# A change to a kernel

A Trainium2 kernel in Tile for eight cores. Each change is traced through the code before it is run; then its result is given, and at the end why.

## The inputs

From the reference program:

~~~python
kernel_name = 'mk_adj_resnorm_d2_adj_r2_7188f0'
_drawn_inputs = setup_float32
def setup_float32(seed: int=0):
    np.random.seed(seed)
    _w = jnp.asarray
    def _rec_inputs():
        import jax
        import jax.numpy as jnp
        _gk = jax.random.key(0)
        x = -0.0002037 + 1 * jax.random.normal(jax.random.fold_in(_gk, 1), (5000, 128), jnp.float32)
        _a = jax.random.bernoulli(jax.random.fold_in(_gk, 2), 0.0032, (5000, 5000))
        _a = jnp.logical_or(_a, jnp.swapaxes(_a, -1, -2))
        _a = jnp.logical_or(_a, jnp.eye(5000, dtype=bool))
        _af = _a.astype(jnp.float32)
        adj = _af
        return (x, adj)
    x, adj = _rec_inputs()
    def _L0_gnn_setup():
        import jax, jax.numpy as jnp
        import numpy as np
        N = 5000
        F = 128
        C = 16
        AL = 0.1
        EPS = 1e-12
        key = jax.random.key(0)
        k1, k2, k3, k4 = jax.random.split(key, 4)
        A = (jax.random.uniform(k1, (N, N)) > 0.99).astype(jnp.float32)
        x = jax.random.normal(k2, (N, F), dtype=jnp.float32)
        h0 = jax.random.normal(k3, (N, F), dtype=jnp.float32)
        labels = jax.random.randint(k4, (N,), 0, C)
        y = jax.nn.one_hot(labels, C, dtype=jnp.float32)
        return {'input': x, 'A': A, 'h0': h0, 'y': y}
    _L0_gnn_all = _L0_gnn_setup()
    _L0_gnn_in = {k: v for k, v in _L0_gnn_all.items() if k in ('h0', 'y')}
    del _L0_gnn_all
    def _L1_gnn_setup():
        import jax, jax.numpy as jnp
        import numpy as np
        N = 3072
        HID = 128
        T = 350
        DENSITY = 0.05
        key = jax.random.key(0)
        k1, k2, k3, k4, k5, k6 = jax.random.split(key, 6)
        h = jax.random.normal(k1, (N, HID), dtype=jnp.float32)
        a = jax.random.uniform(k2, (N, N), dtype=jnp.float32)
        mask = jax.random.uniform(k3, (N, N)) < DENSITY
        adj = jnp.where(mask, a, 0.0)
        simlar = jax.random.normal(k4, (N, N), dtype=jnp.float32)
        s = 1.0 / np.sqrt(HID)
        W_proj = jax.random.uniform(k5, (HID, HID), minval=-s, maxval=s, dtype=jnp.float32)
        b_proj = jnp.zeros((HID,), dtype=jnp.float32)
        W_gcn = jax.random.uniform(k6, (HID, HID), minval=-s, maxval=s, dtype=jnp.float32)
        b_gcn = jnp.zeros((HID,), dtype=jnp.float32)
        return {'h': h, 'adj': adj, 'simlar': simlar, 'W_proj': W_proj, 'b_proj': b_proj, 'W_gcn': W_gcn, 'b_gcn': b_gcn}
    _L1_gnn_all = _L1_gnn_setup()
    _L1_gnn_in = {k: v for k, v in _L1_gnn_all.items() if k in ('W_proj', 'b_proj', 'W_gcn', 'b_gcn')}
    del _L1_gnn_all
    return {'x': x, 'adj': adj, 'L0_gnn_h0': _L0_gnn_in['h0'], 'L0_gnn_y': _L0_gnn_in['y'], 'L1_gnn_W_proj': _L1_gnn_in['W_proj'], 'L1_gnn_b_proj': _L1_gnn_in['b_proj'], 'L1_gnn_W_gcn': _L1_gnn_in['W_gcn'], 'L1_gnn_b_gcn': _L1_gnn_in['b_gcn']}
def setup_float32(seed=0):
    import zlib
    import numpy as np
    out = dict(_drawn_inputs(seed))
    spreads = {'L1_gnn_b_proj': (0.0, 0.1), 'L1_gnn_b_gcn': (0.0, 0.1)}
    factors = {}
    for name, (base, spread) in spreads.items():
        noise = np.random.default_rng([zlib.crc32(name.encode()), seed]).standard_normal(out[name].shape)
        drawn = base * np.exp(spread * noise) if base else spread * noise
        out[name] = jnp.asarray(drawn.astype(out[name].dtype))
    for name, factor in factors.items():
        out[name] = (out[name] * factor).astype(out[name].dtype)
    return out
def setup_inputs():
    return {k: jnp.asarray(v).astype(jnp.bfloat16) for k, v in setup_float32(0).items()}
~~~

## The kernel

This version passes the check below. Parts that the changes do not touch are left out, as marked.

~~~python
from contextlib import ExitStack
import numpy as np
from concourse import bass, mybir, tile
from concourse.kernels.custom_comms.mesh import tile_mesh_allgather_device
BF = mybir.dt.bfloat16
F16 = mybir.dt.float16
F32 = mybir.dt.float32
I32 = mybir.dt.int32
U16 = mybir.dt.uint16
Alu = mybir.AluOpType
Act = mybir.ActivationFunctionType
ET = mybir.EngineType
N = 5000
F = 128
C = 16
R = 8
S = 640
LAST = N - S
DUP = 7 * S - LAST
JB = 40
TOPK = 350.0
SCALE = 256.0
DIRECT = ()
GI = (256, 256, 128)
GS = ((0, 1), (2, 3), (4,))
CHUNKS = ((0, 0, 8), (0, 8, 8), (0, 16, 8), (0, 24, 16), (1, 0, 8), (1, 8, 8), (1, 16, 8), (1, 24, 16), (2, 0, 16), (2, 16, 24))
SP_LOADS = (
# ... lines 28 to 30 left out
UNITS = tuple((g, j, n) for g in range(2) for (j, n) in ((0, 8), (8, 8), (16, 8), (24, 8), (32, 8))) + (
    (2, 0, 16), (2, 16, 16), (2, 32, 8))
def input_shard_spec():
    return {}
ORDER = (
    -8, 0, 2, -2, 4, 6, 140, 48, 8, 144, -2, 10, 148, 23, 44, 12, 30, 152, 47, 42, -1, 172, 26, 156, 14, 18, 20, 174, 34, 160, 38, 16, 176, 178, 164,
    274, 52, 168, 40, 298, 180, 32, 56, 36, 182, 277, 280, 28, 184, 186, 288, -1, 278, 188, 190, 60, 290, 292, 282, 64, 284, 24, 296, 300, 194, 314,
    192, 324, 294, 306, 68, 196, 198, 309, 620, 724, 72, 622, 304, 200, 326, 202, -1, 340, 204, 206, 302, 350, 208, 342, 210, 328, 76, 318, 316, 212,
    214, 80, 618, 334, 322, 312, 352, 218, 348, 366, 84, 330, 220, 320, 88, 376, 379, 216, -1, 355, 356, 344, 368, 310, 222, 380, 360, 92, 226, 394,
    374, 96, 228, 358, 404, 396, 346, 224, 386, 389, 402, 420, 100, 230, 382, 104, 232, 234, 406, 424, 422, 236, 384, 238, 432, 430, 362, 108, 242,
    332, 446, 428, 112, 364, 456, 370, 434, 437, 448, 286, 450, 458, 452, 440, 390, 454, 411, 116, 415, 372, 413, 438, 392, 120, 426, 484, 482, 336,
    472, 508, 124, -2, 486, 338, 128, 511, 476, 512, 244, 490, 474, 398, 493, 240, 400, 488, 463, 478, 132, 624, 442, 626, 246, 628, 464, 250, 630,
    248, 480, 632, 536, 634, 498, 252, 636, 254, 136, -1, 518, 256, 258, 638, 502, 500, 260, 640, 504, 708, 642, 526, 262, 644, 264, 506, 590, 520,
    266, 528, 530, 646, 268, 515, 648, 270, 650, 532, 552, 496, 712, 516, 534, -1, 494, 652, 554, 556, 466, 654, 558, 578, 272, 560, 460, -1, 524,
    656, 582, 408, 580, 470, 584, 658, 586, 660, 468, 744, 662, 606, 738, 664, 726, 592, 444, 774, 666, 610, 616, 608, 416, 668, 596, 612, 670, 614,
    598, 680, 672, 768, 682, 674, 684, 600, 418, 676, 686, 750, 678, 762, 688, 716, 522, 690, 595, 756, 692, 538, 732, -1, 604, 694, 696, 602, 780,
    698, 564, 700, 798, 702, 562, 704, 588, 706, 545, 728, 720, 540, 543, 734, 547, 752, 571, 776, 566, 573, 548, 740, 569, 746, 804, 770, 550, 806,
    764, 758, 736, 576, 754, 748, 730, 742, 772, 574, 812, 778, 760, 766, 814, 784, 782, 816, 802, 800, 834, 790, 786, 818, 836, 820, 788, 838, 792,
    840, 822, 796, 842, 794, 808, 856, 824, 844, 810, 846, 858, 860, 862, 864, 866, 868, 828, 830, 850, 852, 872, 874)
class Plan:
    def __init__(self):
        self.tasks = []
    def add(self, name, engines, fn, *rest, **kw):
        self.tasks.append((list(engines), fn))
    def run(self, idle):
        for o in ORDER:
            if o < 0:
                for _ in range(-o):
                    idle("PE")
            else:
                engines, fn = self.tasks[o // 2]
                fn(engines[o % 2])
def col0(jb):
    return 128 * jb if jb < 35 else LAST + 128 * (jb - 35)
def kernel(tc, ins, outs):
    nc = tc.nc
    out = outs[0]
    x, adj, h0, y = ins["x"], ins["adj"], ins["L0_gnn_h0"], ins["L0_gnn_y"]
    wp, bp, wg, bg = (ins["L1_gnn_W_proj"], ins["L1_gnn_b_proj"], ins["L1_gnn_W_gcn"], ins["L1_gnn_b_gcn"])
    groups = [list(range(8))]
    mask_np = np.zeros((128, 8), dtype=np.float32)
    for q in range(8):
        mask_np[16 * q:16 * q + 16, q] = 1.0
    cst = nc.inline_tensor(np.concatenate([np.eye(128, dtype=np.float32), mask_np], axis=1), name="cst")
    def start_of(eng):
        pid = eng.partition_id()
        return (pid * S - (pid // 7) * DUP).with_bounds(min_val=0, max_val=LAST)
    sb_cm = tc.sbuf_pool(name="sb", bufs=1)
    wk_cm = tc.sbuf_pool(name="wk", bufs=2)
    acc_cm = tc.psum_pool(name="pacc", bufs=1)
    h_cm = tc.psum_pool(name="ph", bufs=1)
    with sb_cm as sb, wk_cm as wk, acc_cm as pa, h_cm as ph, ExitStack() as stack:
        stack.enter_context(tc.manual_schedule())
        A, AC, Fm = {}, {}, {}
        for (g, j0, n) in CHUNKS:
            t = sb.tile([128, n, GI[g]], BF, name=f"a{g}_{j0}")
            for (gg, j, m) in UNITS:
                if gg == g and j0 <= j < j0 + n:
                    A[g, j] = t[:, j - j0:j - j0 + m, :]
            AC[g, j0] = t
        for (g, j0, n) in UNITS:
            Fm[g, j0] = sb.tile([128, n, GI[g]], BF, name=f"f{g}_{j0}")
        xl = sb.tile([128, 5, F], BF, name="xl")
        h0l = sb.tile([128, 5, F], BF, name="h0l")
        xh = sb.tile([128, 5, F], F32, name="xh")
        x1 = sb.tile([128, 5, F], BF, name="x1")
        wpt = sb.tile([128, F], BF, name="wpt")
        wgt = sb.tile([128, F], BF, name="wgt")
        bpt = sb.tile([128, 1], BF, name="bpt")
        bgt = sb.tile([1, F], BF, name="bgt")
        every = [sb.tile([128, R, n, F], BF, name=f"every{g}") for g, n in enumerate((2, 2, 1))]
        mine = [sb.tile([128, n, F], BF, name=f"mine{g}") for g, n in enumerate((2, 2, 1))]
        o_my = [sb.tile([128, n, F], BF, name=f"o_my{g}") for g, n in enumerate((2, 2, 1))]
        fall = sb.tile([128, R, 5], BF, name="fall")
        flag = sb.tile([1, 1], I32, name="flag")
        o_all = [sb.tile([128, R, n, F], BF, name=f"o_all{g}") for g, n in enumerate((2, 2, 1))]
        cstt = sb.tile([128, 136], F32, name="cstt")
        ident = sb.tile([128, 128], BF, name="ident")
        zer = sb.tile([128, 512], BF, name="zer")
        onec = sb.tile([128, 1], BF, name="onec")
        one16 = sb.tile([128, 1], F16, name="one16")
        oner = sb.tile([1, 128], BF, name="oner")
        mhalf = sb.tile([128, 2], F32, name="mhalf")
        bpf = sb.tile([128, 1], F32, name="bpf")
        accA = pa.tile([128, 4, F], F32, name="accA")
        accB = pa.tile([128, 512], F32, name="accB")
        zA = pa.tile([128, 4, F], F32, name="zA")
        hp = ph.tile([128, 2, 256], F32, name="hp")
        def acc(s):
            return accA[:, s, :] if s < 4 else accB[:, 0:128]
        pm = stack.enter_context(tc.psum_pool(name="pm", bufs=2))
        st = start_of(nc.sync)
        stp = start_of(nc.gpsimd)
        with tc.sbuf_pool(name="s0", bufs=1) as s0:
            ypad = s0.tile([128, JB, C], BF, name="ypad")
            yloc = s0.tile([128, 5, C], BF, name="yloc")
            yrep = s0.tile([128, 5, 8, C], BF, name="yrep")
            xs = s0.tile([128, JB, F], BF, name="xs")
            YT = [s0.tile([128, n, 128], BF, name=f"YT{n}") for n in (1, 4)]
            mv0 = s0.tile([128, 8, 256], BF, name="mv0")
            mv12 = s0.tile([128, 8, 384], BF, name="mv12")
            MV = [mv0[:], mv12[:, :, 0:256], mv12[:, :, 256:384]]
            nc.scalar.dma_start(out=ypad[:, 0:8, :], in_=y[0:1024, :].rearrange("(k p) c -> p k c", p=128))
            nc.scalar.dma_start(out=cstt[:], in_=cst[:, :])
            nc.scalar.dma_start(out=ypad[:, 35:40, :], in_=y[LAST:N, :].rearrange("(k p) c -> p k c", p=128))
            nc.sync.dma_start(out=yloc[:], in_=y[bass.ds(st, S), :].rearrange("(k p) c -> p k c", p=128))
            nc.sync.dma_start(out=ypad[:, 8:35, :], in_=y[1024:4480, :].rearrange("(k p) c -> p k c", p=128))
            def load_small(i, _):
                if i < 4:
                    dst, src = ((xl, x), (h0l, h0))[i // 2]
                    if i % 2:
                        nc.gpsimd.dma_start(out=dst[:, 4, :], in_=src[bass.ds(stp + 512, 128), :])
                    else:
                        nc.gpsimd.dma_start(out=dst[:, 0:4, :].rearrange("p (g e) f -> p g e f", e=2),
                                          in_=src[bass.ds(stp, 512), :].rearrange("(g p e) f -> p g e f", g=2, e=2))
                else:
                    dst, src = ((wpt, wp[:, :]), (wgt, wg[:, :]), (bpt, bp[:, None]), (bgt, bg[None, :]))[i - 4]
                    nc.gpsimd.dma_start(out=dst[:], in_=src)
            def load_a(g, a, n):
                j0 = max(j for (gg, j, m) in CHUNKS if gg == g and j <= a)
                nc.sync.dma_start_transpose(out=AC[g, j0][:, a - j0:a - j0 + n, :],
                                            in_=adj[bass.ds(st + 256 * g, GI[g]), col0(a):col0(a) + 128 * n])
            def load_x(a, n):
                nc.sync.dma_start(out=xs[:, a:a + n, :], in_=x[col0(a):col0(a) + 128 * n, :].rearrange("(k p) f -> p k f", p=128))
            nc.vector.memset(zer[:], 0.0)
            nc.vector.memset(onec[:], 1.0)
            nc.vector.memset(oner[:], 1.0)
            nc.gpsimd.memset(one16[:], 1.0)
            nc.vector.memset(mhalf[:], -0.5)
            nc.tensor.matmul(accA[:], lhsT=zer[:, 0:128], rhs=zer[:], start=True, stop=True, skip_group_check=True)
            nc.tensor.matmul(accB[:], lhsT=zer[:, 0:128], rhs=zer[:], start=True, stop=True, skip_group_check=True)
            bt = {}
            pl = Plan()
            add = pl.add
            yT = s0.tile([128, S], BF, name="yT")
            def idle(e):
                nc.tensor.matmul(accB[:, 140:384], lhsT=zer[:, 0:128], rhs=zer[:, 0:244], start=False, stop=True, skip_group_check=True)
            def y_reps(e):
                bt["mp"] = mp = pm.tile([128, 1024], F32, name="mt")[:].bitcast(BF)[:, 0:S]
                for k in range(5):
                    nc.tensor.transpose(mp[:, 128 * k:128 * k + 128], yrep[:, k, :, :], ident[:])
            def y_blocks(e, h):
                n = (1, 4)[h]
                bt["ytp", h] = ytp = hp[:, 1, :].bitcast(BF)[:, 0:128 * n].rearrange("p (n c) -> p n c", n=n)
                for g in range(n):
                    nc.tensor.transpose(ytp[:, g, :], ypad[:, 8 * (g + h):8 * (g + h) + 8, :], ident[:])
            def make_mv(q, eng):
                if eng == "DVE":
                    nc.vector.tensor_scalar(mv0[:, q, :], yT[:, 0:256], cstt[:, 128 + q:129 + q], None, Alu.mult)
                else:
                    nc.scalar.activation(mv0[:, q, :], yT[:, 0:256], Act.Copy, scale=cstt[:, 128 + q:129 + q])
            def copy_mv(q, _):
                nc.sync.dma_start(out=mv12[16 * q:16 * q + 16, q, :], in_=yT[16 * q:16 * q + 16, 256:640])
            add("ident", {"DVE": .14}, lambda e: nc.vector.tensor_copy(ident[:], cstt[:, 0:128]), at=3.1, prio=-9)
            add("ytp0", {"PE": .1}, lambda e: y_blocks(e, 0), ["ident"], -9)
            add("YT0", {"ACT": .2}, lambda e: nc.scalar.copy(YT[0][:], bt["ytp", 0]), ["ytp0"], -9)
            add("yrep", {"DVE": .4}, lambda e: nc.vector.tensor_copy(yrep[:], yloc[:].unsqueeze(2).to_broadcast([128, 5, 8, C])), at=3.8, prio=-9)
            add("mp", {"PE": .5}, y_reps, ["ident", "yrep"], -9)
            add("yT", {"DVE": .4}, lambda e: nc.vector.tensor_copy(yT[:], bt["mp"]), ["mp"], -9)
            add("ytp", {"PE": .5}, lambda e: y_blocks(e, 1), ["ident", "YT0"], -9, at=5.6)
            add("YT", {"ACT": .5}, lambda e: nc.scalar.copy(YT[1][:], bt["ytp", 1]), ["ytp"], -9)
            for q in range(8):
                add(("mvc", q), {"DVE": .23}, lambda e, q=q: nc.vector.tensor_scalar(mv12[:, q, :], yT[:, 256:640], cstt[:, 128 + q:129 + q], None, Alu.mult), ["yT"], -9)
                add(("mv", q), {"DVE": .2, "ACT": .4}, lambda e, q=q: make_mv(q, e), ["yT"], -9)
            prev = None
            for li, (what, a, n) in enumerate(SP_LOADS):
                nxt = SP_LOADS[min(li + 1, len(SP_LOADS) - 1)][0]
                if what == "x":
                    c, fn, key = .182 * n, load_x, ("x", a)
                else:
                    c, fn, key = (.112 if what == 2 else .224) * n + (.105 if nxt == "x" else .36), (lambda j, m, g=what: load_a(g, j, m)), ("A", what, a)
                add(key, {"SP": c}, lambda e, fn=fn, a=a, n=n: fn(a, n), ([prev] if prev else []) + (["sx"] if key == ("x", 0) else []), lat=0.0, at=4.25)
                add(("got", key), {("dma", key): .95}, lambda e: None, [key], lat=0.0)
                prev = key
            for k in range(8):
                add(("s", k), {"Pool": .53}, lambda e, k=k: load_small(k, 1), ["ident"], -9, at=4.2 + .53 * k)
                add(("got", ("s", k)), {("dma", k): 5}, lambda e: None, [("s", k)], lat=0.0)
            add("sx", {"SP": 1.55}, lambda e: None, [("A", 0, 0)], lat=0.0)
            def got_a(g, j0, n):
                return [("got", ("A", w, a)) for w, a, m in SP_LOADS if w == g and a < j0 + n and a + m > j0]
            def got_x(j0, n):
                return [("got", ("x", a)) for w, a, m in SP_LOADS if w == "x" and a < j0 + n and a + m > j0]
            def mm_m(i, o):
                g, j0, n = UNITS[i]
                gi = GI[g]
                mt = pm.tile([128, 1024], F32, name="mt")
                for c in range(0, 1024, 512):
                    jb = j0 + (1024 * o + c) // gi
                    k = 512 // gi
                    nc.tensor.matmul(mt[:, c:c + 512], lhsT=YT[0][:, 0, :] if jb < 8 else YT[1][:, jb // 8 - 1, :], rhs=MV[g][:, jb % 8:jb % 8 + k, :], start=True, stop=True)
                bt["m", i, o] = mt
            def evac(i, o):
                if (i, "s") not in bt:
                    bt[i, "s"] = s0.tile([128, 2048], BF, name="ms", bufs=3)
                nc.scalar.copy(bt[i, "s"][:, 1024 * o:1024 * o + 1024], bt["m", i, o][:])
            def zero_dup(i, eng):
                g, j0, n = UNITS[i]
                if j0 + n == JB:
                    (nc.gpsimd if eng == "Pool" else nc.vector).memset(A[g, j0][0:DUP, 35 - j0, :], 0.0)
            def mul_direct(i, o):
                g, j0, n = UNITS[i]
                if o == 0:
                    bt[i, "b"] = (s0.tile([128, 2048], BF, name="b", bufs=4), s0.tile([128, 2048], BF, name="ab", bufs=2))
                nc.vector.tensor_tensor(bt[i, "b"][0][:, 1024 * o:1024 * o + 1024], bt["m", i, o][:],
                                        A[g, j0].rearrange("p j i -> p (j i)")[:, 1024 * o:1024 * o + 1024], Alu.mult)
            def mul(i):
                g, j0, n = UNITS[i]
                w = n * GI[g]
                b = s0.tile([128, 2048], BF, name="b", bufs=4)
                ab = s0.tile([128, 2048], BF, name="ab", bufs=2)
                nc.vector.tensor_tensor(b[:, 0:w], bt[i, "s"][:, 0:w], A[g, j0].rearrange("p j i -> p (j i)"), Alu.mult)
                bt[i, "b"] = (b, ab)
            def absb(i):
                w = UNITS[i][2] * GI[UNITS[i][0]]
                b, ab = bt[i, "b"]
                nc.vector.tensor_scalar(ab[:, 0:w].bitcast(U16), b[:, 0:w].bitcast(U16), 0x7FFF, None, Alu.bitwise_and)
            def bx(i, o):
                g, j0, n = UNITS[i]
                gi = GI[g]
                b = bt[i, "b"][0]
                for jj in range(n // 2 * o, n // 2 * o + n // 2):
                    jb = j0 + jj
                    for e, s in enumerate(GS[g]):
                        sl = slice(jj * gi + e, (jj + 1) * gi, len(GS[g]))
                        nc.tensor.matmul(acc(s), lhsT=b[:, sl], rhs=xs[:, jb, :], start=False, stop=(jb == JB - 1), skip_group_check=True)
            def rsum(i):
                g, j0, n = UNITS[i]
                gi = GI[g]
                ab = bt[i, "b"][1]
                for jj in range(n):
                    jb = j0 + jj
                    for e, s in enumerate(GS[g]):
                        sl = slice(jj * gi + e, (jj + 1) * gi, len(GS[g]))
                        nc.tensor.matmul(accB[:, 128 + s:129 + s], lhsT=ab[:, sl], rhs=onec[:], start=False, stop=(jb == JB - 1), skip_group_check=True)
            def relu(i):
                u = UNITS[i]
                nc.vector.tensor_scalar(Fm[u[0], u[1]][:], A[u[0], u[1]], 0.0, SCALE, Alu.max, Alu.mult)
            def quarter(i, h):
                u = UNITS[i]
                o = slice(u[2] // 4 * h, u[2] // 4 * h + u[2] // 4)
                return A[u[0], u[1]][:, o, :], Fm[u[0], u[1]][:, o, :]
            def sq(i, h, e):
                a, f = quarter(i, h)
                (nc.gpsimd if e == "Pool" else nc.vector).tensor_tensor(f, f, a, Alu.mult)
            def tanh(i, h):
                u = UNITS[i]
                f = Fm[u[0], u[1]]
                o = slice(u[2] // 2 * h, u[2] // 2 * h + u[2] // 2)
                nc.scalar.activation(f[:, o, :], f[:, o, :], Act.Tanh, scale=1.0 / SCALE)
            def count_mm(i):
                g, j0, n = UNITS[i]
                hv = Fm[g, j0].bitcast(F16)
                for jj in range(n):
                    for e, s in enumerate(GS[g]):
                        nc.tensor.matmul(accB[:, 133 + s:134 + s], lhsT=hv[:, jj, e::len(GS[g])], rhs=one16[:], start=False, stop=(j0 + jj == JB - 1), skip_group_check=True)
            def ln_bufs(n):
                return (wk.tile([128, n, 6], F32, name=f"bs{n}"), wk.tile([128, n, 2], F32, name=f"mv{n}"),
                        wk.tile([128, n], F32, name=f"ve{n}"), wk.tile([128, n], F32, name=f"rs{n}"))
            def ln_step(k, t, st_, n):
                bs, mv, ve, rs = st_
                if k == 0:
                    for e in range(n):
                        nc.vector.bn_stats(bs[:, e, :], t[:, e, :])
                elif k == 1:
                    for e in range(n):
                        nc.vector.bn_aggr(mv[:, e, :], bs[:, e, :])
                else:
                    nc.vector.tensor_scalar(ve[:], mv[:, :, 1], 1e-5, None, Alu.add)
            def add_ln(key, g, deps, prio):
                n = len(GS[g])
                prev = deps
                for k in range(3):
                    add((key, k), {"DVE": (.2 * n, .075 * n, .07)[k]}, lambda e, k=k: ln_step(k, bt[key][0], bt[key][1], n), prev, prio)
                    prev = [(key, k)]
                add((key, "pow"), {"Pool": .5 + .08 * n}, lambda e: ln_pow(bt[key][1], n), prev, prio)
            def ln_pow(st_, n):
                nc.gpsimd.tensor_tensor(st_[3][:], st_[2][:], mhalf[:, 0:n], Alu.pow)
            def ln_norm(t, n, dst, st, eng=None):
                _, mv, _, rs = st
                for e in range(n):
                    (nc.gpsimd if eng == "Pool" else nc.vector).tensor_scalar(dst(e), t[:, e, :], mv[:, e, 0:1], rs[:, e:e + 1], Alu.subtract, Alu.mult)
            def ln_pre(k):
                if k == 2:
                    nc.vector.tensor_copy(bpf[:], bpt[:])
                else:
                    sl = (slice(0, 4), slice(4, 5))[k]
                    nc.vector.scalar_tensor_tensor(xh[:, sl, :], h0l[:, sl, :], 0.1, xl[:, sl, :], Alu.mult, Alu.add)
            def ln_a(g, k):
                n = len(GS[g])
                s_ = GS[g][0]
                if k == 0:
                    bt[g, "rr"] = wk.tile([128, n], F32, name=f"rr{n}")
                    nc.vector.tensor_scalar(bt[g, "rr"][:], accB[:, 128 + s_:128 + s_ + n], 1e-12, 1.0 / 0.9, Alu.max, Alu.mult)
                elif k == 1:
                    nc.vector.reciprocal(bt[g, "rr"][:], bt[g, "rr"][:])
                else:
                    t = wk.tile([128, n, F], F32, name=f"t{n}")
                    bt["ln", g] = (t, ln_bufs(n))
                    for e in range(n):
                        nc.vector.scalar_tensor_tensor(t[:, e, :], acc(s_ + e), bt[g, "rr"][:, e:e + 1], xh[:, s_ + e, :], Alu.mult, Alu.add)
            def ln_b(g):
                t, st_ = bt["ln", g]
                ln_norm(t, len(GS[g]), lambda e: x1[:, GS[g][e], :], st_)
            def h_t(g):
                tp = hp[:, 1, :].bitcast(BF)[:, 0:256].rearrange("p (n c) -> p n c", n=2)
                for e in range(len(GS[g])):
                    nc.tensor.transpose(tp[:, e, :], x1[:, GS[g][e], :], ident[:])
                bt[g, "tp"] = tp
            def h_c(g, eng):
                n, gi = len(GS[g]), GI[g]
                bt[g, "x1T"] = wk.tile([128, 256], BF, name="x1T")
                (nc.scalar.copy if eng == "ACT" else nc.vector.tensor_copy)(bt[g, "x1T"][:, 0:gi].rearrange("f (p e) -> f e p", e=n), bt[g, "tp"][:, 0:n, :])
            def h_p(g):
                bt[g, "hg"] = hp[:, 0, :]
                nc.tensor.matmul(bt[g, "hg"][:, 0:GI[g]], lhsT=wpt[:], rhs=bt[g, "x1T"][:, 0:GI[g]], start=True, stop=True)
            def h_n(g):
                bt[g, "h"] = wk.tile([128, 256], BF, name="h1T")
                nc.scalar.activation(bt[g, "h"][:, 0:GI[g]], bt[g, "hg"][:, 0:GI[g]], Act.Tanh, bias=bpf[:])
            def h_g(g):
                bt[g, "gp"] = gp = hp[:, 1, :].rearrange("p (n f) -> p n f", n=2)
                for e in range(len(GS[g])):
                    nc.tensor.matmul(gp[:, e, :], lhsT=bt[g, "h"][:, 128 * e:128 * e + 128], rhs=wgt[:], start=True, stop=True)
            def h_m(g, eng):
                n = len(GS[g])
                (nc.scalar.copy if eng == "ACT" else nc.vector.tensor_copy)(mine[g][:], bt[g, "gp"][:, 0:n, :])
            nu = len(UNITS)
            half = {i: (0, 1) if UNITS[i][2] * GI[UNITS[i][0]] == 2048 else (0,) for i in range(nu)}
            tiles = [(i, o) for i in range(nu) for o in half[i]]
            for n_, (i, o) in enumerate(tiles):
                g = UNITS[i][0]
                add(("m", i, o), {"PE": .45}, lambda e, i=i, o=o: mm_m(i, o),
                    (["YT0"] if i == 0 else ["YT"]) + ([("mv", q) for q in range(4 * o, 4 * o + 4)] if i == 0 else [("mv", q) for q in range(8)] if g == 0 else [("mvc", q) for q in range(8)]) + ([("ev", *tiles[n_ - 2])] if n_ > 1 else []) + ([("m", *tiles[n_ - 1])] if n_ else []), i - .5)
                if i not in DIRECT:
                    before = [k for k in range(i) if k not in DIRECT]
                    add(("ev", i, o), {"ACT": .91}, lambda e, i=i, o=o: evac(i, o),
                        [("m", i, o)] + ([("mul", before[-3])] if len(before) > 2 else []), i)
            for i in range(nu):
                g, j0, n = UNITS[i]
                w = n * GI[g] / 2048
                rd = got_a(g, j0, n)
                if j0 + n == JB:
                    add(("z", i), {"Pool": .2, "DVE": .14}, lambda e, i=i: zero_dup(i, e), got_a(g, j0, n), i - 2)
                    rd = [("z", i)]
                add(("relu", i), {"DVE": .07 + .53 * w}, lambda e, i=i: relu(i), rd, i - .7)
                for h in range(4):
                    add(("sq", i, h), {"Pool": .05 + 1.06 * w, "DVE": .07 + .27 * w}, lambda e, i=i, h=h: sq(i, h, e), [("cm", i)], i)
                for h in range(2):
                    add(("th", i, h), {"ACT": .1 + .85 * w}, lambda e, i=i, h=h: tanh(i, h), [("sq", i, 2 * h), ("sq", i, 2 * h + 1)], 20 + i)
                room = rd + ([("mul", i - 1)] if i else []) + ([("bx", i - 4, 1)] if i > 3 else []) + ([("rs", i - 2)] if i > 1 else [])
                if i in DIRECT:
                    for o in half[i]:
                        add(("ev", i, o), {"DVE": 1.14}, lambda e, i=i, o=o: mul_direct(i, o), [("m", i, o)] + room, i)
                    add(("mul", i), {"nil": 0.0}, lambda e: None, [("ev", i, half[i][-1])], lat=0.0)
                else:
                    add(("mul", i), {"DVE": .07 + 1.07 * w}, lambda e, i=i: mul(i), [("ev", i, half[i][-1])] + room, i)
                add(("abs", i), {"DVE": .07 + .53 * w}, lambda e, i=i: absb(i), [("mul", i)], i)
                for h in range(2):
                    add(("bx", i, h), {"PE": .5 * w}, lambda e, i=i, h=h: bx(i, h), [("mul", i)] + ([("bx", i, 0)] if h else []) + got_x(j0 + n // 2 * h, n // 2), i)
                add(("rs", i), {"PE": .4 * w}, lambda e, i=i: rsum(i), [("abs", i)], i + .1)
                add(("cm", i), {"PE": .4 * w}, lambda e, i=i: count_mm(i), [("relu", i)], i - .6)
            add(("lnp", 0), {"DVE": .6}, lambda e: ln_pre(0), [("got", ("s", 0)), ("got", ("s", 2))], 4.9)
            add(("lnp", 1), {"DVE": .2}, lambda e: ln_pre(1), [("got", ("s", 1)), ("got", ("s", 3))], 10)
            add(("lnp", 2), {"DVE": .07}, lambda e: ln_pre(2), [("got", ("s", 6))], 5)
            for g in range(3):
                n = len(GS[g])
                last = max(i for i in range(nu) if UNITS[i][0] == g)
                prev = [(k, i) + ((1,) if k == "bx" else ()) for i in range(nu) if UNITS[i][0] == g for k in ("bx", "rs")] + [("lnp", g // 2), ("lnp", 2)]
                pr = (8.4, -10, -10)[g]
                for k in range(3):
# ... lines 400 to 411 left out
            def open_cc(e):
                cc_box.append(cc_stack.enter_context(tc.collective(replica_groups=groups, sems=7, shared_outs=[t[:] for t in (*every, *o_all, fall)])))
            def gather(i, dst, src, pat="R p k f -> S p R k f"):
                cc = cc_box[0]
                inc = cc.remote_dma_broadcast_einops(dst, src, remote_sem=cc.sems[i], repeat=pat)
                cc.wait_inc(cc.sems[i], inc, acquire=[dst])
            def zs(s):
                return zA[:, s, :] if s < 4 else accB[:, 384:512]
            def z_init(again=False):
                for s in range(5):
                    nc.tensor.matmul(zs(s), lhsT=oner[:], rhs=bgt[:], start=(s == 0 or (again and s == 4)), stop=False, skip_group_check=True)
            def z_mm(i, piece):
                g, j0, n = UNITS[i]
                for jj in range(n):
                    r, l = (j0 + jj) // 5, (j0 + jj) % 5
                    if l // 2 == piece:
                        for e, s in enumerate(GS[g]):
                            nc.tensor.matmul(zs(s), lhsT=Fm[g, j0][:, jj, e::len(GS[g])], rhs=every[piece][:, r, l % 2, :],
                                             start=False, stop=False, skip_group_check=True)
# ... lines 431 to 440 left out
            fgt = sb.tile([128, 5], BF, name="fgt")
            fs = sb.tile([1, 1], F32, name="fs")
            def flag_all(e):
                gather(6, fall[:], fgt[:], "R p k -> S p R k")
            def flag_mm(e):
                bt["fp"] = hp[0:1, 0, 0:5 * R]
                nc.tensor.matmul(bt["fp"], lhsT=onec[:], rhs=fall[:].rearrange("p r k -> p (r k)"), start=True, stop=True)
            def flag_sum(e):
                nc.vector.tensor_reduce(out=fs[:], in_=bt["fp"], op=Alu.add, axis=mybir.AxisListType.X)
                nc.vector.tensor_copy(flag[:], fs[:])
            def flag_my(e):
                nc.vector.tensor_scalar(fgt[:], accB[:, 133:138], TOPK, 0.5, Alu.is_le, Alu.is_lt)
# ... lines 453 to 457 left out
            def fin_a(g):
                n, b = len(GS[g]), GS[g][0]
                t2 = wk.tile([128, n, F], F32, name=f"t{n}")
                zz = zA[:, b:b + n, :] if g < 2 else accB[:, 384:512].rearrange("p (e f) -> p e f", e=1)
                nc.vector.scalar_tensor_tensor(t2[:], zz, 0.0, x1[:, b:b + n, :], Alu.max, Alu.add)
                bt["fin", g] = (t2, ln_bufs(n))
            def fin_b(g):
                n, b = len(GS[g]), GS[g][0]
                t2, st_ = bt["fin", g]
                ln_norm(t2, n, lambda e: o_my[g][:, e, :], st_)
            def store(g, q):
                n = len(GS[g])
                lo = DUP // 2 if g == 0 else 0
                if q == 0:
                    nc.sync.dma_start(out=o4[:, 256 * g:256 * g + GI[g], :].rearrange("r (p e) f -> p r e f", e=n), in_=o_all[g][:, 0:7, :, :])
                else:
                    nc.scalar.dma_start(out=out[LAST + 256 * g + lo * n:LAST + 256 * g + GI[g], :].rearrange("(p e) f -> p e f", e=n), in_=o_all[g][lo:, 7, :, :])
# ... lines 475 to 487 left out
        with tc.sbuf_pool(name="tl", bufs=1) as tl:
            fb = nc.values_load(flag[0:1, 0:1], min_val=0, max_val=S * R)
            with tc.If(fb > 0, preferred_fallthrough_block=False):
                filt = tl.tile([128, JB * 128], F32, name="filt")
                work = tl.tile([128, JB * 128], F32, name="work")
                raw = tl.tile([128, JB * 128], BF, name="raw")
                fT = tl.tile([128, 128], BF, name="fT")
                mx = tl.tile([128, 8], F32, name="mx")
# ... lines 496 to 533 left out
~~~

## The check

Each version is built for the chip and then run in the instruction-level simulator with its race detector on. The run must end, and the outputs must be finite and agree with the reference within bounds. A version can fail by a data race, a semaphore race, a deadlock, NaN or inf, wrong values, a read of memory that it has not written, or a refusal by the build. The simulator fills memory that was never written with NaN and refuses most reads of bytes that still belong to an earlier tile. Tile gives a tile its slot at its first write; tiles of one tag take their slots in the order in which the code first writes them, while other ready work may be reordered; a deadlock over slots is found when the kernel is built.

## Change 1, to the kernel above

~~~diff
--- before.py
+++ after.py
@@ -33,20 +33,20 @@
 def input_shard_spec():
     return {}
 ORDER = (
-    -8, 0, 2, -2, 4, 6, 140, 48, 8, 144, -2, 10, 148, 23, 44, 12, 30, 152, 47, 42, -1, 172, 26, 156, 14, 18, 20, 174, 34, 160, 38, 16, 176, 178, 164,
-    274, 52, 168, 40, 298, 180, 32, 56, 36, 182, 277, 280, 28, 184, 186, 288, -1, 278, 188, 190, 60, 290, 292, 282, 64, 284, 24, 296, 300, 194, 314,
-    192, 324, 294, 306, 68, 196, 198, 309, 620, 724, 72, 622, 304, 200, 326, 202, -1, 340, 204, 206, 302, 350, 208, 342, 210, 328, 76, 318, 316, 212,
-    214, 80, 618, 334, 322, 312, 352, 218, 348, 366, 84, 330, 220, 320, 88, 376, 379, 216, -1, 355, 356, 344, 368, 310, 222, 380, 360, 92, 226, 394,
-    374, 96, 228, 358, 404, 396, 346, 224, 386, 389, 402, 420, 100, 230, 382, 104, 232, 234, 406, 424, 422, 236, 384, 238, 432, 430, 362, 108, 242,
-    332, 446, 428, 112, 364, 456, 370, 434, 437, 448, 286, 450, 458, 452, 440, 390, 454, 411, 116, 415, 372, 413, 438, 392, 120, 426, 484, 482, 336,
-    472, 508, 124, -2, 486, 338, 128, 511, 476, 512, 244, 490, 474, 398, 493, 240, 400, 488, 463, 478, 132, 624, 442, 626, 246, 628, 464, 250, 630,
-    248, 480, 632, 536, 634, 498, 252, 636, 254, 136, -1, 518, 256, 258, 638, 502, 500, 260, 640, 504, 708, 642, 526, 262, 644, 264, 506, 590, 520,
-    266, 528, 530, 646, 268, 515, 648, 270, 650, 532, 552, 496, 712, 516, 534, -1, 494, 652, 554, 556, 466, 654, 558, 578, 272, 560, 460, -1, 524,
-    656, 582, 408, 580, 470, 584, 658, 586, 660, 468, 744, 662, 606, 738, 664, 726, 592, 444, 774, 666, 610, 616, 608, 416, 668, 596, 612, 670, 614,
-    598, 680, 672, 768, 682, 674, 684, 600, 418, 676, 686, 750, 678, 762, 688, 716, 522, 690, 595, 756, 692, 538, 732, -1, 604, 694, 696, 602, 780,
-    698, 564, 700, 798, 702, 562, 704, 588, 706, 545, 728, 720, 540, 543, 734, 547, 752, 571, 776, 566, 573, 548, 740, 569, 746, 804, 770, 550, 806,
-    764, 758, 736, 576, 754, 748, 730, 742, 772, 574, 812, 778, 760, 766, 814, 784, 782, 816, 802, 800, 834, 790, 786, 818, 836, 820, 788, 838, 792,
-    840, 822, 796, 842, 794, 808, 856, 824, 844, 810, 846, 858, 860, 862, 864, 866, 868, 828, 830, 850, 852, 872, 874)
+    -8, 0, 2, -2, 4, 6, 16, 8, -2, 10, 140, 142, 144, 20, 12, 24, 146, 240, -1, 264, 14, 254, -2, 246, 28, 148, 243, 32, 248, 150, 152, 266, 258, 256,
+    154, 156, 245, 290, 36, 158, 160, 280, 274, 262, 40, 162, 164, 269, 270, -1, 282, 166, 168, 292, 288, 272, 170, 306, 172, 44, 316, 174, 176, 298,
+    295, 48, -1, 301, 276, 308, 180, 296, 260, 52, 332, 178, 314, 56, 284, 344, 318, 250, 108, 184, 360, 342, 252, 286, 320, 60, 310, 346, 182, 64,
+    323, 370, 116, 334, 186, 188, 326, 362, 340, 304, 325, 192, 68, 349, 368, 386, 302, 312, 72, 124, -1, 190, 352, 388, 390, 372, 194, 76, 196, 398,
+    394, 80, 200, 424, 128, 396, 354, 202, 584, 392, 381, 336, 278, 412, 338, 84, 330, 422, 132, 88, 414, 416, 350, 198, 375, 420, 450, 92, 376, 356,
+    204, 438, 96, 208, 358, 476, 136, 474, 403, 364, 452, 459, 206, 478, 366, 440, 210, 100, 212, 112, 502, 214, 456, 216, 588, 504, 446, 590, 218,
+    220, 592, 454, 594, 448, 104, 382, 224, 596, 486, 442, 598, 460, 600, 464, 444, 602, 418, 462, 674, 604, 468, 222, 466, 606, 690, 480, 608, 472,
+    226, 492, 610, 228, 378, 470, 612, 557, 230, 494, 614, 496, 120, 616, 500, 384, 518, 678, 498, 482, 232, 618, 234, 236, 400, 620, 520, 522, 622,
+    526, 404, 544, 408, 524, 528, 238, 406, 624, 548, 626, 550, 628, 572, 630, 410, 698, 546, 576, 430, 488, 632, 552, 574, 578, 428, 634, 586, 328,
+    580, 636, 740, 646, 638, 648, 485, 692, 426, 640, 650, 490, 642, 652, 704, 644, 722, 654, 682, 434, 656, 716, 433, 658, 728, 507, 746, 510, 436,
+    660, 558, 662, 710, 664, 582, 512, 530, 666, 734, 668, 561, 670, 562, 554, 516, 672, 730, 533, 686, 508, 770, 724, 568, 706, 718, 534, 514, 700,
+    742, 694, 536, 540, 712, 748, 726, 702, 538, 720, 708, 714, 696, 732, 778, 750, 564, 542, 744, 738, 780, 736, 772, 566, 756, 800, 752, 570, 782,
+    762, 760, 784, 802, 786, 758, 804, 754, 806, 788, 764, 808, 768, 766, -1, 822, 790, 810, 774, 776, 812, 824, 826, 828, 830, 832, 834, 794, 796,
+    816, 818, 838, 840)
 class Plan:
     def __init__(self):
         self.tasks = []
@@ -68,10 +68,7 @@
     x, adj, h0, y = ins["x"], ins["adj"], ins["L0_gnn_h0"], ins["L0_gnn_y"]
     wp, bp, wg, bg = (ins["L1_gnn_W_proj"], ins["L1_gnn_b_proj"], ins["L1_gnn_W_gcn"], ins["L1_gnn_b_gcn"])
     groups = [list(range(8))]
-    mask_np = np.zeros((128, 8), dtype=np.float32)
-    for q in range(8):
-        mask_np[16 * q:16 * q + 16, q] = 1.0
-    cst = nc.inline_tensor(np.concatenate([np.eye(128, dtype=np.float32), mask_np], axis=1), name="cst")
+    cst = nc.inline_tensor(np.eye(128, dtype=np.float32), name="cst")
     def start_of(eng):
         pid = eng.partition_id()
         return (pid * S - (pid // 7) * DUP).with_bounds(min_val=0, max_val=LAST)
@@ -104,7 +101,7 @@
         fall = sb.tile([128, R, 5], BF, name="fall")
         flag = sb.tile([1, 1], I32, name="flag")
         o_all = [sb.tile([128, R, n, F], BF, name=f"o_all{g}") for g, n in enumerate((2, 2, 1))]
-        cstt = sb.tile([128, 136], F32, name="cstt")
+        cstt = sb.tile([128, 128], F32, name="cstt")
         ident = sb.tile([128, 128], BF, name="ident")
         zer = sb.tile([128, 512], BF, name="zer")
         onec = sb.tile([128, 1], BF, name="onec")
@@ -122,19 +119,16 @@
         st = start_of(nc.sync)
         stp = start_of(nc.gpsimd)
         with tc.sbuf_pool(name="s0", bufs=1) as s0:
-            ypad = s0.tile([128, JB, C], BF, name="ypad")
+            ypad = s0.tile([128, JB, 32], BF, name="ypad")
             yloc = s0.tile([128, 5, C], BF, name="yloc")
-            yrep = s0.tile([128, 5, 8, C], BF, name="yrep")
+            yrep = s0.tile([128, 5, 4, 32], BF, name="yrep")
             xs = s0.tile([128, JB, F], BF, name="xs")
-            YT = [s0.tile([128, n, 128], BF, name=f"YT{n}") for n in (1, 4)]
-            mv0 = s0.tile([128, 8, 256], BF, name="mv0")
-            mv12 = s0.tile([128, 8, 384], BF, name="mv12")
-            MV = [mv0[:], mv12[:, :, 0:256], mv12[:, :, 256:384]]
-            nc.scalar.dma_start(out=ypad[:, 0:8, :], in_=y[0:1024, :].rearrange("(k p) c -> p k c", p=128))
+            YT = [s0.tile([128, n, 128], BF, name=f"YT{n}") for n in (2, 8)]
+            nc.scalar.dma_start(out=ypad[:, 0:8, 0:C], in_=y[0:1024, :].rearrange("(k p) c -> p k c", p=128))
             nc.scalar.dma_start(out=cstt[:], in_=cst[:, :])
-            nc.scalar.dma_start(out=ypad[:, 35:40, :], in_=y[LAST:N, :].rearrange("(k p) c -> p k c", p=128))
+            nc.scalar.dma_start(out=ypad[:, 35:40, 0:C], in_=y[LAST:N, :].rearrange("(k p) c -> p k c", p=128))
             nc.sync.dma_start(out=yloc[:], in_=y[bass.ds(st, S), :].rearrange("(k p) c -> p k c", p=128))
-            nc.sync.dma_start(out=ypad[:, 8:35, :], in_=y[1024:4480, :].rearrange("(k p) c -> p k c", p=128))
+            nc.sync.dma_start(out=ypad[:, 8:35, 0:C], in_=y[1024:4480, :].rearrange("(k p) c -> p k c", p=128))
             def load_small(i, _):
                 if i < 4:
                     dst, src = ((xl, x), (h0l, h0))[i // 2]
@@ -152,6 +146,8 @@
                                             in_=adj[bass.ds(st + 256 * g, GI[g]), col0(a):col0(a) + 128 * n])
             def load_x(a, n):
                 nc.sync.dma_start(out=xs[:, a:a + n, :], in_=x[col0(a):col0(a) + 128 * n, :].rearrange("(k p) f -> p k f", p=128))
+            nc.vector.memset(yrep[:, :, :, C:32], 0.0)
+            nc.gpsimd.memset(ypad[:, :, C:32], 0.0)
             nc.vector.memset(zer[:], 0.0)
             nc.vector.memset(onec[:], 1.0)
             nc.vector.memset(oner[:], 1.0)
@@ -166,32 +162,26 @@
             def idle(e):
                 nc.tensor.matmul(accB[:, 140:384], lhsT=zer[:, 0:128], rhs=zer[:, 0:244], start=False, stop=True, skip_group_check=True)
             def y_reps(e):
-                bt["mp"] = mp = pm.tile([128, 1024], F32, name="mt")[:].bitcast(BF)[:, 0:S]
                 for k in range(5):
-                    nc.tensor.transpose(mp[:, 128 * k:128 * k + 128], yrep[:, k, :, :], ident[:])
+                    nc.tensor.transpose(bt["mp"][:, 128 * k:128 * k + 128], yrep[:, k, :, :], ident[:])
             def y_blocks(e, h):
-                n = (1, 4)[h]
-                bt["ytp", h] = ytp = hp[:, 1, :].bitcast(BF)[:, 0:128 * n].rearrange("p (n c) -> p n c", n=n)
-                for g in range(n):
-                    nc.tensor.transpose(ytp[:, g, :], ypad[:, 8 * (g + h):8 * (g + h) + 8, :], ident[:])
-            def make_mv(q, eng):
-                if eng == "DVE":
-                    nc.vector.tensor_scalar(mv0[:, q, :], yT[:, 0:256], cstt[:, 128 + q:129 + q], None, Alu.mult)
-                else:
-                    nc.scalar.activation(mv0[:, q, :], yT[:, 0:256], Act.Copy, scale=cstt[:, 128 + q:129 + q])
-            def copy_mv(q, _):
-                nc.sync.dma_start(out=mv12[16 * q:16 * q + 16, q, :], in_=yT[16 * q:16 * q + 16, 256:640])
+                if h == 0:
+                    mp = pm.tile([128, 1024], F32, name="mt")[:].bitcast(BF)
+                    bt["mp"], ytp = mp[:, 0:S], mp[:, 1024:1280]
+                else:
+                    ytp = hp[:].rearrange("p a b -> p (a b)").bitcast(BF)
+                n = (2, 8)[h]
+                bt["ytp", h] = ytp = ytp.rearrange("p (n c) -> p n c", n=n)
+                for t in range(n):
+                    nc.tensor.transpose(ytp[:, t, :], ypad[:, 4 * t + 8 * h:4 * t + 8 * h + 4, :], ident[:])
             add("ident", {"DVE": .14}, lambda e: nc.vector.tensor_copy(ident[:], cstt[:, 0:128]), at=3.1, prio=-9)
             add("ytp0", {"PE": .1}, lambda e: y_blocks(e, 0), ["ident"], -9)
             add("YT0", {"ACT": .2}, lambda e: nc.scalar.copy(YT[0][:], bt["ytp", 0]), ["ytp0"], -9)
-            add("yrep", {"DVE": .4}, lambda e: nc.vector.tensor_copy(yrep[:], yloc[:].unsqueeze(2).to_broadcast([128, 5, 8, C])), at=3.8, prio=-9)
-            add("mp", {"PE": .5}, y_reps, ["ident", "yrep"], -9)
+            add("yrep", {"DVE": .35}, lambda e: nc.vector.tensor_copy(yrep[:, :, :, 0:C], yloc[:].unsqueeze(2).to_broadcast([128, 5, 4, C])), at=3.8, prio=-9)
+            add("mp", {"PE": .5}, y_reps, ["ytp0", "yrep"], -9)
             add("yT", {"DVE": .4}, lambda e: nc.vector.tensor_copy(yT[:], bt["mp"]), ["mp"], -9)
-            add("ytp", {"PE": .5}, lambda e: y_blocks(e, 1), ["ident", "YT0"], -9, at=5.6)
-            add("YT", {"ACT": .5}, lambda e: nc.scalar.copy(YT[1][:], bt["ytp", 1]), ["ytp"], -9)
-            for q in range(8):
-                add(("mvc", q), {"DVE": .23}, lambda e, q=q: nc.vector.tensor_scalar(mv12[:, q, :], yT[:, 256:640], cstt[:, 128 + q:129 + q], None, Alu.mult), ["yT"], -9)
-                add(("mv", q), {"DVE": .2, "ACT": .4}, lambda e, q=q: make_mv(q, e), ["yT"], -9)
+            add("ytp", {"PE": .8}, lambda e: y_blocks(e, 1), ["ident", "YT0"], -9, at=5.6)
+            add("YT", {"ACT": .95}, lambda e: nc.scalar.copy(YT[1][:], bt["ytp", 1]), ["ytp"], -9)
             prev = None
             for li, (what, a, n) in enumerate(SP_LOADS):
                 nxt = SP_LOADS[min(li + 1, len(SP_LOADS) - 1)][0]
@@ -199,13 +189,12 @@
                     c, fn, key = .182 * n, load_x, ("x", a)
                 else:
                     c, fn, key = (.112 if what == 2 else .224) * n + (.105 if nxt == "x" else .36), (lambda j, m, g=what: load_a(g, j, m)), ("A", what, a)
-                add(key, {"SP": c}, lambda e, fn=fn, a=a, n=n: fn(a, n), ([prev] if prev else []) + (["sx"] if key == ("x", 0) else []), lat=0.0, at=4.25)
+                add(key, {"SP": c}, lambda e, fn=fn, a=a, n=n: fn(a, n), ([prev] if prev else []), lat=0.0, at=4.25)
                 add(("got", key), {("dma", key): .95}, lambda e: None, [key], lat=0.0)
                 prev = key
             for k in range(8):
-                add(("s", k), {"Pool": .53}, lambda e, k=k: load_small(k, 1), ["ident"], -9, at=4.2 + .53 * k)
+                add(("s", k), {"Pool": .53}, lambda e, k=k: load_small(k, 1), ["ident"], -9, at=(18, 33, 20.5, 35, 23, 25.5, 28, 30.5)[k])
                 add(("got", ("s", k)), {("dma", k): 5}, lambda e: None, [("s", k)], lat=0.0)
-            add("sx", {"SP": 1.55}, lambda e: None, [("A", 0, 0)], lat=0.0)
             def got_a(g, j0, n):
                 return [("got", ("A", w, a)) for w, a, m in SP_LOADS if w == g and a < j0 + n and a + m > j0]
             def got_x(j0, n):
@@ -214,25 +203,30 @@
                 g, j0, n = UNITS[i]
                 gi = GI[g]
                 mt = pm.tile([128, 1024], F32, name="mt")
-                for c in range(0, 1024, 512):
-                    jb = j0 + (1024 * o + c) // gi
-                    k = 512 // gi
-                    nc.tensor.matmul(mt[:, c:c + 512], lhsT=YT[0][:, 0, :] if jb < 8 else YT[1][:, jb // 8 - 1, :], rhs=MV[g][:, jb % 8:jb % 8 + k, :], start=True, stop=True)
+                for jj in range(n):
+                    jb = j0 + jj
+                    a, u = jb % 4, jb // 4
+                    yt = YT[0][:, u, :] if u < 2 else YT[1][:, u - 2, :]
+                    if len(half[i]) == 1:
+                        if jj % 4 == 2:
+                            nc.tensor.matmul(accB[:, 140:144], lhsT=zer[:, 0:128], rhs=zer[:, 0:4], start=False, stop=True, skip_group_check=True)
+                        c = 512 * (jj % 2) + gi * (jj // 2)
+                    elif a // 2 == o:
+                        c = 512 * (jj % 2) + gi * (jj // 4)
+                    else:
+                        continue
+                    nc.tensor.matmul(mt[:, c:c + gi], lhsT=yt[32 * a:32 * a + C, :], rhs=yT[32 * a:32 * a + C, 256 * g:256 * g + gi], start=True, stop=True)
                 bt["m", i, o] = mt
             def evac(i, o):
                 if (i, "s") not in bt:
                     bt[i, "s"] = s0.tile([128, 2048], BF, name="ms", bufs=3)
-                nc.scalar.copy(bt[i, "s"][:, 1024 * o:1024 * o + 1024], bt["m", i, o][:])
+                k, w = len(half[i]), UNITS[i][2] * GI[UNITS[i][0]]
+                nc.scalar.copy(bt[i, "s"][:, 0:w].rearrange("p (h o b i) -> p h o b i", o=k, b=2, i=GI[UNITS[i][0]])[:, :, o, :, :],
+                               bt["m", i, o][:].rearrange("p (b h i) -> p h b i", b=2, i=GI[UNITS[i][0]]))
             def zero_dup(i, eng):
                 g, j0, n = UNITS[i]
                 if j0 + n == JB:
                     (nc.gpsimd if eng == "Pool" else nc.vector).memset(A[g, j0][0:DUP, 35 - j0, :], 0.0)
-            def mul_direct(i, o):
-                g, j0, n = UNITS[i]
-                if o == 0:
-                    bt[i, "b"] = (s0.tile([128, 2048], BF, name="b", bufs=4), s0.tile([128, 2048], BF, name="ab", bufs=2))
-                nc.vector.tensor_tensor(bt[i, "b"][0][:, 1024 * o:1024 * o + 1024], bt["m", i, o][:],
-                                        A[g, j0].rearrange("p j i -> p (j i)")[:, 1024 * o:1024 * o + 1024], Alu.mult)
             def mul(i):
                 g, j0, n = UNITS[i]
                 w = n * GI[g]
@@ -359,7 +353,7 @@
             for n_, (i, o) in enumerate(tiles):
                 g = UNITS[i][0]
                 add(("m", i, o), {"PE": .45}, lambda e, i=i, o=o: mm_m(i, o),
-                    (["YT0"] if i == 0 else ["YT"]) + ([("mv", q) for q in range(4 * o, 4 * o + 4)] if i == 0 else [("mv", q) for q in range(8)] if g == 0 else [("mvc", q) for q in range(8)]) + ([("ev", *tiles[n_ - 2])] if n_ > 1 else []) + ([("m", *tiles[n_ - 1])] if n_ else []), i - .5)
+                    ["YT0", "yT"] + (["YT"] if i else []) + ([("ev", *tiles[n_ - 2])] if n_ > 1 else []) + ([("m", *tiles[n_ - 1])] if n_ else []), i - .5)
                 if i not in DIRECT:
                     before = [k for k in range(i) if k not in DIRECT]
                     add(("ev", i, o), {"ACT": .91}, lambda e, i=i, o=o: evac(i, o),
~~~

### Trace

1. The diff in order.
- `ORDER` is replaced whole. It indexes the task list, entry `o` being task `o // 2` on engine `o % 2`.
- `mask_np` goes, and `cst` and `cstt` shrink to [128,128].
- `ypad` becomes [128,40,32], `yrep` [128,5,4,32], and `YT` holds 2 and 8 blocks. `mv0`, `mv12` and `MV` go.
- The three `ypad` loads write columns `0:C`. Two memsets fill columns `C:32`, on DVE for `yrep` and Pool for `ypad`.
- `y_blocks(0)` now takes the first `mt` slot and shares it with `y_reps`. `y_blocks(1)` takes all of `hp`.
- The `mv`, `mvc` and `sx` tasks go. The `at` values of the small loads change.
- `mm_m` becomes 16-row matmuls at partitions 0, 32, 64 and 96, with dummies into `accB[:, 140:144]`. `evac` is re-viewed and `mul_direct` removed.
- The deps of `m` become `YT0`, `yT` and `YT`.

2. Numbering. Tasks 0–7 run from `ident` to `YT`. In the old list, 24 tasks preceded the loads and the small loads sat at 140, 144, …, 168, so 24 + 2L = 70 and L = 23. Now the loads are 16, 20, …, 104, the small loads 108, …, 136, and `m`/`ev` start at task 70, which is 140. The old `sx`, 172 = task 86, has no successor, in agreement with its removal. There are 25 tiles, so `m`/`ev` span 140–238, and unit 0's `relu` is 240.

3. Are names bound before use? The order begins 0, 2, 4, 6, 16, 8, 10: `ident`, `ytp0`, `YT0`, `yrep`, first load, `mp`, `yT`. `y_reps` uses `bt["mp"]`, set by `bt["mp"], ytp = mp[:, 0:S], mp[:, 1024:1280]` in `ytp0`, which comes earlier. `YT` (14) precedes 148 = `m(1,0)`. `half` is a closure variable assigned before `run` calls `mm_m`.

4. Slots of `mt` (two). The y tile takes slot 0, tile 0 slot 1, tile 1 slot 0, and so on. 148 (tile 2) follows 142 (ev 0), 172 (tile 8) follows 166 (ev 6), 228 (tile 22) follows 222 (ev 20), and 236 (tile 24) follows 230 (ev 22). For `ms` (three): 166 follows 254 (`mul(0)`), 174 follows 280, 182 follows 306. For `b` (four): 360 (`mul(4)`) follows 260 (`bx(0,1)`). No slot cycle appears at these points.

5. Layout of y. `ytp[:, t, :]` transposes four blocks of 32 columns, so block a lands on partitions 32a..32a+31, labels first. h=0 covers blocks 0–7. h=1 starts at 8 and ends with t=7 on blocks 36–39. `mp[:, 0:640]` takes 1280 bytes of bank 0, and bf16 column 1024 starts bank 1. `hp` is 2048 bytes, exactly 8×128 bf16. Columns C:32 are zeroed before the transposes read them, and loads and memsets touch disjoint bytes. `yT` rows 32a..32a+15 hold the local labels, because `yrep` repeats them four times. Every byte read has a writer.

6. Legality and space. Starts 0/32/64/96 are the row positions the Trainium skill lists for TensorE tile positions, and both operands share the start. Widths are 256 or 128. Removing `mv0` and `mv12` frees 10240 bytes per partition, against 2560 gained in `ypad` and `YT`.

7. `evac` against `mm_m`. For 2048-wide units, the output index is jj = 4h+2o+b and the input column 512b + gi·h. `mm_m` writes 512·(jj%2) + gi·(jj//4). With gi=256, o=1: jj = 2, 3, 6, 7 at columns 0, 512, 256, 768, so the views match. With gi=128, o=0: jj = 0, 1, 4, 5, 8, 9, 12, 13 fill both banks. For the last unit k=1, jj = 2h+b and column 512b + 128h, equal to `512 * (jj % 2) + gi * (jj // 2)`. Values agree everywhere.

8. Does each bank receive one row tile? `mt` is two banks. In a 2048-wide unit, o=0 admits a=0 and a=1, which `jj % 2` sends to banks 0 and 1; o=1 does the same with a=2 and a=3. Each bank of such a tile therefore sees one row tile. A slot is reused only after its previous contents have been read, by ACT and for the y tile also by DVE, and those reads waited for the earlier matmuls. Units 0–11 close.

9. Unit 12 is (2,32,8) with `half` = (0,), so all eight matmuls share one tile. By hand:
- jj=0, a=0, bank 0, column 0
- jj=1, a=1, bank 1
- dummy, 128 rows, `accB`
- jj=2, a=2, bank 0, column 128
- jj=3, a=3, bank 1
- jj=4, a=0, bank 0, column 256
- jj=5, a=1, bank 1
- dummy
- jj=6, a=2, bank 0
- jj=7, a=3, bank 1

The dummy uses every row group, so it stands between a=0 and a=2 at jj=2 and jj=6. The condition is `if jj % 4 == 2:`, which is false at jj=4. Is anything else between jj=2 (row tile 64) and jj=4 (row tile 0), both in bank 0 and on all 128 output partitions? Only jj=3, on rows 96–111.

10. Does queue order suffice there? The Trainium skill on TensorE says matmuls on different row groups run concurrently, starting about 4 ns apart, with LDWEIGHTS pulled ahead when row groups differ. A 128-column matmul lasts far longer than two such starts. In-order completion does not prevent overlapping writes. The skill's PSUM page says different row tiles may not access one bank at the same time, that nothing in the ISA restricts it, and that two TensorE writes from different row tiles of one tiling mode into one bank × quadrant also raise the collision. Tile gives two TensorE instructions queue order only, which does not cover row tiles. Both matmuls carry `start=True`, and no semaphore wait falls between them. jj=3 and jj=5 repeat the conflict in bank 1 (a=3, a=1).

11. Remaining places. The dummy adds zero to `accB` columns 140–143, outside the sums at 128–137 and z at 384–511. `accB` is another bank and the dummy spans all rows, so it creates no new row-tile pair. `idle` is not called inside `mm_m`. The contents of `SP_LOADS` and part of `ln_a` scheduling are left out; nothing is concluded from them.

12. Weighing. Values, layouts, slots and spaces agree. The fault found is jj=2 against jj=4 and jj=3 against jj=5 in unit 12, on every schedule, because the order inside `mm_m` is fixed. It would be met as a PSUM bank conflict between unordered TensorE writes. The remaining doubt is whether the detector models overlap across row tiles. The forecast is a data race.

Verdict before the run: it fails with a data race (chance of passing: 40 in 100).

### Result

The version failed with a data race.

~~~text
concourse.bass_interp.WorkerRaceCondition: Worker process crashed during simulation: 1 (exit code 1), 2 (exit code 1), 3 (exit code 1), 4 (exit code 1), 5 (exit code 1), 6 (exit code 1), 7 (exit code 1), 8 (exit code 1)
Worker 1 raised bass_rust.PsumBankConflict: PSUM bank conflict (core 0): PE WRITE(mt_1064) and the earlier PE WRITE(mt_1064) both use PSUM bank 4, partitions 0-31, and nothing orders them: the earlier instruction is PE instruction #1276 and engine PE is only synchronized with PE instructions through #1242. PSUM collision: two Tensor Engine matmuls from different row tiles (stationary operands at SBUF partitions 0 and 64, tiling mode 32x128) write the same PSUM bank quadrant (partitions 0-127 and 0-127) without ordering. The PE array runs different row tiles of one tiling mode concurrently; on  [cut]
Prior Instruction I-1065 :  PE Matmult wait:S[Activation_88]>=38 out=[dt.float32@mt_1064_set:[[1024, 128], [1, 128]]] in=[dt.bfloat16@yT_195_set+512:[[640, 16], [1, 128]], dt.bfloat16@YT8_180_set+768:[[1024, 16], [1, 128]]] start_tensor_calc=True stop_tensor_calc=True tile_size=(32, 128) tile_position=(0, 0) ldweights=False  layer=timed_kernel
Current Instruction I-1068 :  PE Matmult out=[dt.float32@mt_1064_set+128:[[1024, 128], [1, 128]]] in=[dt.bfloat16@yT_195_set+41472:[[640, 16], [1, 128]], dt.bfloat16@YT8_180_set+66304:[[1024, 16], [1, 128]]] start_tensor_calc=True stop_tensor_calc=True tile_size=(32, 128) tile_position=(64, 0) ldweights=False  layer=timed_kernel
Prior Instruction Traceback:
File "kernel.py", line 480, in kernel
pl.run(idle)
File "kernel.py", line 62, in run
fn(engines[o % 2])
File "kernel.py", line 355, in <lambda>
add(("m", i, o), {"PE": .45}, lambda e, i=i, o=o: mm_m(i, o),
~~~

## Trying a fix

Step 9 has the right unit but trusts the dummy. I-1065 reads `YT8` offset 768, block 6, and `yT` column 512 at position (0, 0): unit 12, jj=0. I-1068 writes `mt` column 128 from row 64: jj=2, bank 4. Between them `mm_m` issues jj=1 and the `accB[:, 140:144]` matmul, yet the earlier instruction is #1276 and PE is synchronized only through #1242. So for the checker that matmul orders nothing; the explanatory sentence is cut after "on". `half[12]` is (0,), so four row tiles share two banks; jj=1/jj=3 and the pairs in step 10 conflict likewise. Each row tile can be given its own bank. Two `mt` tiles, split by `a // 2` as in units 0 to 11, supply it. Opening both inside task m and emptying both inside ev keeps the task numbers in `ORDER`.

~~~diff
--- before.py
+++ after.py
@@ -203,25 +203,22 @@
                 g, j0, n = UNITS[i]
                 gi = GI[g]
-                mt = pm.tile([128, 1024], F32, name="mt")
-                for jj in range(n):
-                    jb = j0 + jj
-                    a, u = jb % 4, jb // 4
-                    yt = YT[0][:, u, :] if u < 2 else YT[1][:, u - 2, :]
-                    if len(half[i]) == 1:
-                        if jj % 4 == 2:
-                            nc.tensor.matmul(accB[:, 140:144], lhsT=zer[:, 0:128], rhs=zer[:, 0:4], start=False, stop=True, skip_group_check=True)
-                        c = 512 * (jj % 2) + gi * (jj // 2)
-                    elif a // 2 == o:
-                        c = 512 * (jj % 2) + gi * (jj // 4)
-                    else:
-                        continue
-                    nc.tensor.matmul(mt[:, c:c + gi], lhsT=yt[32 * a:32 * a + C, :], rhs=yT[32 * a:32 * a + C, 256 * g:256 * g + gi], start=True, stop=True)
-                bt["m", i, o] = mt
+                for q in ((0, 1) if len(half[i]) == 1 else (o,)):
+                    mt = pm.tile([128, 1024], F32, name="mt")
+                    for jj in range(n):
+                        jb = j0 + jj
+                        a, u = jb % 4, jb // 4
+                        yt = YT[0][:, u, :] if u < 2 else YT[1][:, u - 2, :]
+                        if a // 2 == q:
+                            c = 512 * (jj % 2) + gi * (jj // 4)
+                            nc.tensor.matmul(mt[:, c:c + gi], lhsT=yt[32 * a:32 * a + C, :], rhs=yT[32 * a:32 * a + C, 256 * g:256 * g + gi], start=True, stop=True)
+                    bt["m", i, q] = mt
             def evac(i, o):
                 if (i, "s") not in bt:
                     bt[i, "s"] = s0.tile([128, 2048], BF, name="ms", bufs=3)
-                k, w = len(half[i]), UNITS[i][2] * GI[UNITS[i][0]]
-                nc.scalar.copy(bt[i, "s"][:, 0:w].rearrange("p (h o b i) -> p h o b i", o=k, b=2, i=GI[UNITS[i][0]])[:, :, o, :, :],
-                               bt["m", i, o][:].rearrange("p (b h i) -> p h b i", b=2, i=GI[UNITS[i][0]]))
+                gi = GI[UNITS[i][0]]
+                w = UNITS[i][2] * gi
+                for q in ((0, 1) if len(half[i]) == 1 else (o,)):
+                    nc.scalar.copy(bt[i, "s"][:, 0:w].rearrange("p (h o b i) -> p h o b i", o=2, b=2, i=gi)[:, :, q, :, :],
+                                   bt["m", i, q][:].rearrange("p (b h i) -> p h b i", b=2, i=gi)[:, 0:w // (4 * gi), :, :])
             def zero_dup(i, eng):
                 g, j0, n = UNITS[i]
~~~

Every `mt` bank now receives one row tile between evacuations. Unit 12 fills columns 0:256 and 512:768 of each tile, and `evac` reads exactly those, giving jj = 4h + 2q + b. The new risk is the extra slot: its previous holder is tile 23, whose ev is entry 234, ahead of m at 236, so no slot cycle arises. PSUM space and task numbers stay. A later fault in left-out lines remains possible, since the run stopped here. Chance of passing: 82 in 100.

The patched version passed the check.

The pass confirms that separate `mt` tiles for the row-tile pairs of unit 12, with their second slot and copy, close the conflict in the simulator; the patched version was not run on a chip. This is a cure: different row tiles no longer share an `mt` bank within unit 12, and the change's 16-row matmuls stay. It gives up the single tile and single ACT copy of the last unit, whose second tile waits for tile 23's evacuation. The pass does not test the `mm_m` and `evac` hunks separately.

## Why change 1 failed

The deciding rule is the one on the Trainium skill's PSUM page: different row tiles may not write one bank at the same time, and software has to order them. Queue order on TensorE does not.

Before the change nothing could break it here. Each `mm_m` matmul contracted over all 128 partitions, with the masked `mv0` and `mv12` selecting the labels, so `mt` was written by full-height matmuls and no bank met two row tiles.

The trace had the rule and the unit, but took the full-height dummy into `accB` as a separation. The checker reported a pair on both sides of it, so for the checker this full-height matmul in between orders nothing. Row tiles are kept apart by separate banks, by separate 32-partition quadrants of a bank, or by a wait that follows the first write's completion or an explicit drain between the two writes. Here every output spans all four quadrants.

A chip would be harmed (not run). Whether the dummy orders jj=0 and jj=2 on silicon was not tested, but jj=2 and jj=4 have no dummy between them, and such writes give error 1004 at 4 or more columns.

The trace in hindsight. Steps 9 and 10 decided it: row tiles sharing a bank in unit 12, with only queue order.

Step 9 places the dummy correctly, but where "so it stands between a=0 and a=2 at jj=2 and jj=6" counts it as a separation, that does not hold for the checker, which reported a pair across the dummy.

Step 12 is therefore incomplete at "jj=2 against jj=4 and jj=3 against jj=5"; the first pair met is jj=0 with jj=2. The later pairs lack even the dummy, but the failing run stopped before them, and the patched version no longer has them.

The doubt whether the detector models row tiles is settled: it does.

To carry over. When matmuls are split into row tiles by operand start partition, list for each PSUM bank and 32-partition quadrant which row tiles write it before the next semaphore-ordered read, odd-sized last unit included, and do not count a full-height dummy matmul as ordering them.
